# A change to a kernel

A Trainium2 kernel in raw Bass. Each change is traced through the code before it is run; then its result is given, and at the end why.

## The kernel

This version passes the check below. Parts that the changes do not touch are left out, as marked.

~~~python
import concourse.bass as bass
from concourse import mybir
from contextlib import ExitStack
F32 = mybir.dt.float32
I32 = mybir.dt.int32
ALU = mybir.AluOpType
ACT = mybir.ActivationFunctionType
AXX = mybir.AxisListType.X
P = 128
D = 32
ROW = 40
W_SRC, W_DST, W_SLO, W_DLO, W_A3, W_A32 = 0, 1, 2, 3, 4, 7
NY = 16
HEADS = 4
EH = 128
STEPS = 6
U = 4
Q = 4
# ... lines 19 to 21 left out
    def __init__(self, engine, sem, base=0):
        self.engine, self.sem, self.base, self.n = engine, sem, base, 0
# ... lines 24 to 35 left out
    k.NP = k.NB * P
# ... lines 37 to 44 left out
    k.NT = (need + body - 1) // body * body
    k.TURNS = k.NT // body
    k.BC = (k.NT + P - 1) // P
    return k
def semaphores(k, ctx, prefix=""):
# ... lines 50 to 54 left out
def rows_of(ap, p=P):
    return ap.rearrange("(b p) f -> p b f", p=p)
def spread(vector, parts=P):
    return vector.rearrange("(a f) -> a f", a=1).to_broadcast([parts, vector.shape[0]])
# ... lines 59 to 62 left out
        last = k.nc.tensor.matmul(flat[:, b * 512:(b + 1) * 512], k.zeros[:, 0:P], k.zeros[:, :],
                                  start=True, stop=True)
    last.then_inc(done, 1)
def layernorm_relu(k, step, x, h, big, small, squares_summed, scaled):
    v = k.nc.vector
    wide = [P, k.NB, D]
# ... lines 69 to 84 left out
        sb = lambda n, s, d=F32: ctx.enter_context(nc.sbuf_tensor(n, s, d))
        sem = semaphores(k, ctx)
# ... lines 87 to 102 left out
        block = ctx.enter_context(nc.Block())
# ... lines 104 to 136 left out
        def _(act):
            layernorm_root(k, act, small, squares_summed, scaled)
            act.wait_ge(pad_made, 3)
            n = Q * Q
            for s in range(2):
                view = k.edges[s].rearrange("(p c t) w -> p c (t w)", p=P, c=n)
                for c in range(n):
                    act.dma_start(view[:, c, :], pad[:, :, :].rearrange("p t w -> p (t w)")).then_inc(padded, 16)
            act.wait_ge(padded, 2 * n * 16)
# ... lines 146 to 161 left out
        def _(pe):
            pe.wait_ge(consts, 5)
            pe.wait_ge(loaded, 16 * n_loads[0])
            flip = nc.tensor.transpose
            for c in range(8):
                flip(tp[:, c // 4, c % 4 * P:c % 4 * P + P], en2_rows[:, c, :], k.ident[:, :])
            flip(tp[0:D, 2, 0:EH], en1_rows[:, :], k.ident[:, :])
            for s in range(2):
                flip(tp[0:D, 2, P + s * 96:P + s * 96 + 96], gru_rows[:, s, :], k.ident[0:96, 0:96])
            flip(tp[0:D, 3, 0:D], lin_rows[:, :], k.ident[0:D, 0:D]).then_inc(turned, 1)
# ... lines 172 to 194 left out
def place_edges(k, a):
    nc = k.nc
    T1 = k.TC + 1
    with ExitStack() as ctx:
        sb = lambda n, s, d=F32: ctx.enter_context(nc.sbuf_tensor(n, s, d))
        sem = semaphores(k, ctx)
# ... lines 201 to 209 left out
        last = sb("last", [P, 2, k.NB])
# ... lines 211 to 218 left out
        block = ctx.enter_context(nc.Block())
        @block.sync
        def _(sp):
            sp.wait_ge(cleared, 1)
            for s, name in enumerate(("src", "dst")):
                sp.dma_start(keys[:, s, 0:k.TC], a[name][0:k.TC * P].rearrange("(p t) -> p t", p=P)).then_inc(loaded, 16)
                sp.dma_start(keys[0:k.REM, s, k.TC:T1], column(a[name][k.TC * P:k.E])).then_inc(loaded, 16)
            sp.wait_ge(table, 1)
            with nc.allow_non_contiguous_dma(reason="a small table is turned"):
                sp.dma_start(k.block_dram[:, :].rearrange("s (c p) -> p s c", p=P), of_tile_i[:, :, :]).then_inc(tabled, 16)
            sp.wait_ge(tabled, 16)
            sp.dma_start(k.tile_block[0:1, :, U:U + k.BC * P], k.block_dram.rearrange("(a s) t -> a s t", a=1)).then_inc(tabled, 16)
            sp.wait_ge(tabled, 32)
        @block.gpsimd
        def _(pool):
            step = Steps(pool, numbered)
            step(nc.gpsimd.iota(tile_no[:, :], [[P, k.BC]], base=0, channel_multiplier=1,
                                allow_small_or_imprecise_dtypes=True))
        @block.tensor
        def _(pe):
            pe.wait_ge(counted, 1)
            for s in range(2):
                nc.tensor.matmul(sums[:, s, 0, 0:k.NB], k.ones[:, :], count[:, s, :], start=True, stop=True)
                done = nc.tensor.matmul(sums[:, s, 1, 0:k.NB], k.below[:, :], count[:, s, :], start=True, stop=True)
            done.then_inc(summed, 1)
        @block.vector
        def _(dve):
# ... lines 246 to 265 left out
            for s in range(2):
# ... lines 267 to 274 left out
                wide = [P, k.BC, k.NB]
# ... lines 276 to 298 left out
def sort_edges(k, a):
    nc = k.nc
    C = 11
    turns = k.TC // (2 * C)
    assert turns * 2 * C == k.TC
    with ExitStack() as ctx:
        sb = lambda n, s, d=F32: ctx.enter_context(nc.sbuf_tensor(n, s, d))
        sem = semaphores(k, ctx)
        attr3 = sb("attr3", [P, k.TC + 1, 3])
        rows = [sb(f"rows{h}", [P, C, ROW]) for h in range(2)]
        to = [sb(f"to{h}", [P, 2, C], I32) for h in range(2)]
        loaded = sem("attr3_in")
        attr_in = [sem(f"attr32_in{h}") for h in range(2)]
        packed, free, put, cleared = sem("packed"), sem("rows_free"), sem("placed"), sem("rows_cleared")
        sent = k.sent
        started = sem("scatter_started")
        block = ctx.enter_context(nc.Block())
# ... lines 316 to 318 left out
        def _(sp):
            sp.dma_start(attr3[:, 0:k.TC, :], a["edge_attr_3"][0:k.TC * P, :].rearrange("(p t) f -> p t f", p=P)).then_inc(loaded, 16)
            sp.dma_start(attr3[0:k.REM, k.TC, :], a["edge_attr_3"][k.TC * P:k.E, :]).then_inc(loaded, 16)
            sp.wait_ge(cleared, 2)
            with sp.Fori(0, turns) as i:
                for h in range(2):
                    sp.wait_ge(free, 2 * i + h + 1)
                    sp.dma_start(rows[h][:, :, W_A32:W_A32 + D],
                                 main[:, bass.ds(i * (2 * C) + h * C, C), :]).then_inc(attr_in[h], 16)
            sp.wait_ge(free, 2 * turns + 1)
            sp.dma_start(rows[0][0:k.REM, 0, W_A32:W_A32 + D], a["edge_attr_32"][k.TC * P:k.E, :]).then_inc(attr_in[0], 16)
# ... lines 330 to 365 left out
        def _(act):
            act.sem_inc(free, 2)
            with act.Fori(0, turns) as i:
                for h in range(2):
                    act.wait_ge(sent[h], EACH * i + EACH)
                    act.sem_inc(free, 1)
def read_sorted(k):
    nc = k.nc
    C = k.NT // Q // Q
    with ExitStack() as ctx:
        sb = lambda n, s, d=F32: ctx.enter_context(nc.sbuf_tensor(n, s, d))
        sem = semaphores(k, ctx)
# ... lines 378 to 385 left out
        used, steps, made, stored = sem("sorted_used"), sem("read_steps"), sem("harm_made"), sem("harm_stored")
# ... lines 387 to 389 left out
        block = ctx.enter_context(nc.Block())
        @block.sync
        def _(sp):
            with sp.Fori(0, n // 2) as i:
                for h in range(2):
                    sp.wait_ge(used, 2 * i + h + 1)
                    for s in range(2):
                        sp.dma_start(rows[s][h][:, :, :], view[s][:, bass.ds((2 * i + h) * C, C), :]).then_inc(rows_in[h], 16)
        @block.scalar
        def _(act):
            with act.Fori(0, n // 2) as i:
                for h in range(2):
                    act.wait_ge(squared, 2 * i + h + 1)
                    nc.scalar.activation(t[:, :, 0], t[:, :, 0], ACT.Sqrt).then_inc(rooted, 1)
                    act.wait_ge(made, 2 * i + h + 1)
                    act.dma_start(k.harm_dram.rearrange("p (t j) -> p t j", j=NY)[:, bass.ds((2 * i + h) * C, C), :],
                                  harm[h][:, :, :]).then_inc(stored, 16)
                    act.wait_ge(stored, (2 * i + h + 3) * 16)
# ... lines 408 to 466 left out
def project_nodes(k, name, src, rhs, width, sinks, sink, finish=None, store=None):
    nc, G = k.nc, k.G
    with ExitStack() as ctx:
        sb = lambda n, s, d=F32: ctx.enter_context(nc.sbuf_tensor(f"{name}_{n}", s, d))
        pb = lambda n, s: ctx.enter_context(nc.psum_tensor(f"{name}_{n}", s, F32))
        sem = semaphores(k, ctx, f"{name}_")
        group, flat = sb("group", [P, G, D]), sb("flat", [D, G * P])
        turned_ps, product = pb("turned_ps", [D, 1024]), pb("product", [P, 512])
        copied, turned, flattened = sem("copied"), sem("turned"), sem("flattened")
        multiplied, sunk, steps, stored = sem("multiplied"), sem("sunk"), sem("steps"), sem("stored")
        block = ctx.enter_context(nc.Block())
        @block.gpsimd
        def _(pool):
            with pool.Fori(0, k.NG) as g:
                pool.wait_ge(turned, g + 1)
                nc.gpsimd.tensor_copy(group[:, :, :], src[:, bass.ds(g * G, G), :]).then_inc(copied, 1)
        @block.tensor
        def _(pe):
            pe.sem_inc(turned, 1)
            with pe.Fori(0, k.NG) as g:
                pe.wait_ge(copied, g + 1)
                for j in range(G):
                    last = nc.tensor.transpose(turned_ps[:, j * P:(j + 1) * P], group[:, j, :], k.ident[:, :])
                last.then_inc(turned, 1)
                pe.wait_ge(flattened, g + 1)
                pe.wait_ge(sunk, g + 1)
                for j in range(G):
                    last = nc.tensor.matmul(product[:, j * width:(j + 1) * width], flat[:, j * P:(j + 1) * P],
                                            rhs, start=True, stop=True)
                last.then_inc(multiplied, 1)
        @block.scalar
        def _(act):
            act.sem_inc(multiplied, 1)
            with act.Fori(0, k.NG) as g:
                act.wait_ge(turned, g + 2)
                act.wait_ge(multiplied, g + 1)
                nc.scalar.activation(flat[:, :], turned_ps[:, 0:G * P], ACT.Copy).then_inc(flattened, 1)
        @block.vector
        def _(dve):
            step = Steps(dve, steps)
            dve.sem_inc(sunk, 1)
            taken = product[:, 0:G * width].rearrange("p (j w) -> p j w", w=width)
# ... lines 509 to 519 left out
        def _(sp):
            if store:
                sp.wait_ge(stored, 1)
                for to, what in store:
                    sp.dma_start(rows_of(to), what).then_inc(stored, 16)
                sp.wait_ge(stored, 1 + 16 * len(store))
def harmonic_table(k):
    nc, G = k.nc, k.G
    with ExitStack() as ctx:
        sb = lambda n, s, d=F32: ctx.enter_context(nc.sbuf_tensor(n, s, d))
        sem = semaphores(k, ctx)
        group, flat, wide = sb("t0_group", [P, G, D]), sb("t0_flat", [D, G * P]), sb("t0_wide", [P, 2, G, NY * D])
        turned_ps = ctx.enter_context(nc.psum_tensor("t0_turned", [D, 1024], F32))
        product = ctx.enter_context(nc.psum_tensor("t0_product", [P, 6, 512], F32))
        copied, turned, flattened = sem("t0_copied"), sem("t0_turned_s"), sem("t0_flattened")
        multiplied, taken, stored = sem("t0_multiplied"), sem("t0_taken"), sem("t0_stored")
        out = rows_of(k.harm_table)
        block = ctx.enter_context(nc.Block())
        @block.gpsimd
        def _(pool):
            with pool.Fori(0, k.NG) as g:
                pool.wait_ge(turned, g + 1)
                nc.gpsimd.tensor_copy(group[:, :, :], k.H[:, bass.ds(g * G, G), :]).then_inc(copied, 1)
        @block.tensor
        def _(pe):
            pe.sem_inc(turned, 1)
            pe.sem_inc(taken, 6)
            with pe.Fori(0, k.NG) as g:
                pe.wait_ge(copied, g + 1)
# ... lines 549 to 552 left out
                for j in range(G):
                    pe.wait_ge(taken, g * G + j + (6 if j == 0 else 1))
# ... lines 555 to 557 left out
        def _(act):
            with act.Fori(0, k.NG) as g:
                act.wait_ge(turned, g + 2)
                act.wait_ge(taken, g * G + 6)
                nc.scalar.activation(flat[:, :], turned_ps[:, 0:G * P], ACT.Copy).then_inc(flattened, 1)
        @block.vector
        def _(dve):
            dve.sem_inc(stored, 16)
            for g in range(k.NG):
                if g >= 1:
                    dve.wait_ge(stored, g * 16)
                for j in range(G):
                    dve.wait_ge(multiplied, g * G + j + 1)
                    nc.vector.tensor_copy(wide[:, g % 2, j, :], product[:, j % 6, :]).then_inc(taken, 1)
        @block.sync
        def _(sp):
            for g in range(k.NG):
                sp.wait_ge(taken, 6 + (g + 1) * G)
                sp.dma_start(out[:, g * G:(g + 1) * G, :], wide[:, g % 2, :, :]).then_inc(stored, 16)
                sp.wait_ge(stored, 16 * (g + 2))
def gather(k, pool, s, c, q, free, copied, started, index, table, into, landed, before=0):
    g = k.nc.gpsimd
    pool.wait_ge(free, c + (before + 1))
    g.tensor_copy(index[q][:, :], k.other[s][:, bass.ds(c * U, U)]).then_inc(copied, 1)
    pool.wait_ge(copied, c + (before + 1))
    pool.sem_inc(started, 1)
    for u in range(U):
        g.indirect_dma_start(into[q][:, u, :], None, table,
                             bass.IndirectOffsetOnAxis(ap=index[q][:, u:u + 1], axis=0)).then_inc(landed[q], 16)
def one_hot_away(k, s, c, hot, near):
    for u in range(U):
        last = k.nc.scalar.activation(hot[:, u, :], k.iota[:, :], ACT.Abs, bias=k.neglo[s][:, bass.ds(c * U + u, 1)])
    last.then_inc(near, 1)
# ... lines 591 to 595 left out
def harmonic_layer(k):
    nc, s = k.nc, 1
    with ExitStack() as ctx:
        sb = lambda n, sh, d=F32: ctx.enter_context(nc.sbuf_tensor(n, sh, d))
        pb = lambda n, sh: ctx.enter_context(nc.psum_tensor(n, sh, F32))
        sem = semaphores(k, ctx)
        index = [sb(f"h_index{q}", [P, U], I32) for q in range(Q)]
        got = [sb(f"h_got{q}", [P, U, NY * D]) for q in range(Q)]
        harm = [sb(f"h_harm{q}", [P, U, NY]) for q in range(Q)]
        attr = [sb(f"h_attr{q}", [P, U, D]) for q in range(Q)]
        hot = [sb(f"h_hot{q}", [P, U, P]) for q in range(Q)]
# ... lines 607 to 614 left out
        free, copied, started = sem("h_free"), sem("h_copied"), sem("h_started")
        landed, base = k.landed, k.landed_base
        loaded = [sem(f"h_loaded{q}") for q in range(Q)]
        stored = [sem(f"h_stored{q}") for q in range(Q)]
        near, made, flipped, flat = sem("h_near"), sem("h_made"), sem("h_flipped"), sem("h_flat")
# ... lines 620 to 622 left out
        block = ctx.enter_context(nc.Block())
        @block.sync
        def _(sp):
            with sp.Fori(0, k.TURNS) as i:
                for q in range(Q):
                    c = i * Q + q
                    sp.wait_ge(free, c + 1)
                    sp.dma_start(harm[q][:, :, :], k.harm_dram.rearrange("p (t j) -> p t j", j=NY)[:, bass.ds(c * U, U), :]).then_inc(loaded[q], 16)
                    sp.dma_start(attr[q][:, :, :], rows[:, bass.ds(c * U, U), W_A32:W_A32 + D]).then_inc(loaded[q], 16)
        @block.gpsimd
        def _(pool):
            with pool.Fori(0, k.TURNS) as i:
                for q in range(Q):
                    gather(k, pool, s, i * Q + q, q, free, copied, started, index, k.harm_table, got, landed)
        @block.scalar
        def _(act):
            for q in range(Q):
                act.sem_inc(stored[q], 16)
            with act.Fori(0, k.TURNS) as i:
                for q in range(Q):
# ... lines 643 to 646 left out
                    nc.scalar.activation(turned[q % 2][:, :], turned_ps[q % 2][:, :], ACT.Copy).then_inc(flat, 1)
                    act.wait_ge(near, c + 1)
                    one_hot_of(k, hot[q]).then_inc(made, 1)
                    act.wait_ge(hidden_done, c + 1)
                    act.wait_ge(stored[q], 16 * i + 16)
                    nc.scalar.activation(hidden[q][:, :], hidden_ps[q % 2][:, :], ACT.Relu, bias=k.en1_b[:, 0:1]).then_inc(hidden_made, 1)
                    act.wait_ge(hidden_made, c + 1)
                    act.dma_start(k.hid_dram[:, bass.ds(c * (U * P), U * P)], hidden[q][:, :]).then_inc(stored[q], 16)
            for q in range(Q):
                act.wait_ge(stored[q], 16 * (k.TURNS + 1))
            layernorm_root(k, act, small, squares_summed, scaled)
        @block.tensor
        def _(pe):
            pe.sem_inc(free, Q)
            zero_psum(k, sums, 4, steps)
            with pe.Fori(0, k.TURNS) as i:
                for q in range(Q):
# ... lines 664 to 671 left out
                    pe.wait_ge(made, c + 1)
# ... lines 673 to 678 left out
        def _(dve):
            v = nc.vector
            dve.sem_inc(msg_made, 2)
            with dve.Fori(0, k.TURNS) as i:
                for q in range(Q):
                    c = i * Q + q
                    dve.wait_ge(msg_made, c + 1)
                    dve.wait_ge(landed[q], i * (16 * U) + (base + 16 * U))
# ... lines 687 to 693 left out
                    v.tensor_reduce(msg[q][:, :, :].rearrange("p u o -> p (u o)"),
                                    product[q % 2][:, :, :].rearrange("p u (o j) -> p (u o) j", j=NY), AXX, ALU.add).then_inc(msg_made, 1)
# ... lines 696 to 700 left out
    k.landed_base += 1 * k.TURNS * 16 * U
def attention_tables(k):
    nc = k.nc
    with ExitStack() as ctx:
        sb = lambda n, s, d=F32: ctx.enter_context(nc.sbuf_tensor(n, s, d))
        sem = semaphores(k, ctx)
        least = sb("at_least", [P, 2])
        table = sb("at_table", [P, k.NB, D + HEADS])
        moved = sb("at_moved", [P, k.NB, HEADS])
        row = sb("at_row", [1, 2])
        ps = ctx.enter_context(nc.psum_tensor("at_ps", [P, 512], F32))
        steps, ready, turned, reduced, spread_s, stored = (sem(f"at_{n}") for n in ("steps", "ready", "turned", "reduced", "spread", "stored"))
        half = k.scores[:, :, HEADS:2 * HEADS]
        block = ctx.enter_context(nc.Block())
        @block.vector
        def _(dve):
            v = nc.vector
            step = Steps(dve, steps)
            step(v.tensor_copy(table[:, :, 0:D], k.H[:, :, :]))
            step(v.tensor_copy(table[:, :, D:D + HEADS], half))
            step(v.tensor_copy(moved[:, :, :], half))
            v.tensor_reduce(least[:, 0:1], moved[:, :, :].rearrange("p b h -> p (b h)"), AXX, ALU.min).then_inc(ready, 1)
            dve.wait_ge(turned, 1)
# ... lines 724 to 730 stand in the diff
        def _(pe):
            pe.wait_ge(ready, 1)
            nc.tensor.transpose(ps[0:1, 0:P], least[:, 0:1], k.ident[:, :]).then_inc(turned, 1)
            pe.wait_ge(reduced, 1)
            nc.tensor.matmul(ps[:, 256:257], k.ones[0:1, :], row[0:1, 0:1], start=True, stop=True).then_inc(spread_s, 1)
# ... lines 736 to 814 stand in the diff
    nc = k.nc
    with ExitStack() as ctx:
        steps = semaphores(k, ctx)("own_steps")
        own_t = ctx.enter_context(nc.sbuf_tensor("own_t", [P, k.NB, HEADS], F32))
        block = ctx.enter_context(nc.Block())
        @block.vector
        def _(dve):
            v = nc.vector
            step = Steps(dve, steps)
            wide = [P, k.NB, HEADS]
            step(v.tensor_scalar(k.own[:, :, 0:HEADS], k.scores[:, :, 0:HEADS], k.fcb[:, 0:1], None, ALU.add))
            step(v.tensor_scalar(own_t[:, :, :], k.most[:, :, :], k.least[:, 0:1], None, ALU.subtract))
            step(v.tensor_tensor(own_t[:, :, :], own_t[:, :, :], k.own[:, :, 0:HEADS], ALU.add))
            step(v.scalar_tensor_tensor(k.own[:, :, HEADS:2 * HEADS], own_t[:, :, :], 0.2, own_t[:, :, :], ALU.mult, ALU.max))
            step(v.memset(k.pooled[:, :, :], 0.0))
def attention_layer(k):
    nc, s, W = k.nc, 0, HEADS * D + HEADS
    with ExitStack() as ctx:
# ... lines 833 to 839 stand in the diff
        score = sb("a_score", [P, 2, U, HEADS])
        load = [sb(f"a_load{q}", [P, U, W]) for q in range(Q)]
# ... lines 842 to 859 stand in the diff
                act.wait_ge(scored, i * Q + (q + 1))
                nc.scalar.activation(load[q % Q][:, :, HEADS * D:W], score[:, q % 2, :, :], ACT.Exp).then_inc(powered, 1)
            def turn(i, first=False):
                for q in range(Q):
                    c = i * Q + q
                    act.wait_ge(free, c + 1)
                    one_hot_away(k, s, c, hot[q], near)
                    act.wait_ge(near, c + 1)
                    one_hot_of(k, hot[q]).then_inc(made, 1)
                    act.wait_ge(turned, c + 1)
                    nc.scalar.activation(cold[q % 2][:, :, :].rearrange("p u e -> p (u e)"), turned_ps[q % 2][:, :], ACT.Copy).then_inc(flat, 1)
                    if q >= 1 or not first:
                        power(i, q - 1)
            turn(0, first=True)
# ... lines 874 to 877 left out
        def _(pe):
            def sum_up(i, q):
                pe.wait_ge(loaded, i * Q + (q + 1))
                pe.wait_ge(added, i * Q + (q + 1))
                for u in range(U):
                    last = nc.tensor.matmul(sums[q % 2][:, u, 0:W], hot[q % Q][:, u, :], load[q % Q][:, u, :], start=True, stop=True)
                last.then_inc(free, 1)
            def turn(i, first=False):
                for q in range(Q):
                    c = i * Q + q
                    pe.wait_ge(made, c + 1)
                    for u in range(U):
                        last = nc.tensor.transpose(turned_ps[q % 2][:, u * P:(u + 1) * P], hot[q][:, u, :], k.ident[:, :])
# ... lines 891 to 893 left out
                    for u in range(U):
                        last = nc.tensor.matmul(own_ps[q % 2][:, u * 2 * HEADS:(u + 1) * 2 * HEADS], cold[q % 2][:, u, :],
                                                k.own[:, bass.ds(at[u], 1), :].rearrange("p a h -> p (a h)"), start=True, stop=True)
                    last.then_inc(owned, 1)
                    if q >= 1 or not first:
                        sum_up(i, q - 1)
            pe.sem_inc(free, Q)
            pe.sem_inc(added, 2)
            turn(0, first=True)
            with pe.Fori(1, k.TURNS) as i:
                turn(i)
            sum_up(k.TURNS - 1, Q - 1)
        @block.vector
        def _(dve):
            v = nc.vector
# ... lines 909 to 915 stand in the diff
                step(v.tensor_tensor(z, got[q][:, :, D:D + HEADS], own[:, :, 0, :], ALU.add))
                step(v.scalar_tensor_tensor(z, z, 0.2, z, ALU.mult, ALU.max))
                step(v.tensor_tensor(z, z, own[:, :, 1, :], ALU.subtract))
                step(v.tensor_scalar(z, z, 0.0, None, ALU.min))
                dve.sem_inc(scored, 1)
            def weigh(i, q):
                dve.wait_ge(powered, i * Q + (q + 1))
                p, f = load[q % Q], got[q % Q]
                for u in range(U):
                    wide = [P, HEADS, D]
                    last = v.tensor_tensor(p[:, u, 0:HEADS * D].rearrange("p (h f) -> p h f", h=HEADS),
                                           f[:, u, 0:D].unsqueeze(1).to_broadcast(wide),
                                           p[:, u, HEADS * D:W].unsqueeze(2).to_broadcast(wide), ALU.mult)
                last.then_inc(loaded, 1)
            def add(i, q):
# ... lines 931 to 934 left out
                for u in range(U):
                    to = k.pooled[:, bass.ds(at[u], 1), :].rearrange("p a w -> p (a w)")
                    step(v.tensor_tensor(to, to, sums[q % 2][:, u, 0:W], ALU.add))
                dve.sem_inc(added, 1)
            def turn(i, first=False):
                for q in range(Q):
                    rate(i, q)
                    if q >= 1 or not first:
                        weigh(i, q - 1)
                    if q >= 2 or not first:
                        add(i, q - 2)
            turn(0, first=True)
            with dve.Fori(1, k.TURNS) as i:
                turn(i)
# ... lines 949 to 955 stand in the diff
        sb = lambda n, s, d=F32: ctx.enter_context(nc.sbuf_tensor(n, s, d))
        sem = semaphores(k, ctx)
        share = sb("o_share", [P, k.NB, HEADS])
        group, flat = sb("o_group", [P, G, P]), sb("o_flat", [P, G * P])
        big, small = sb("ln_big2", [P, k.NB, D]), sb("ln_small2", [P, 2, k.NB])
        turned_ps = ctx.enter_context(nc.psum_tensor("o_turned", [P, 1024], F32))
        product = ctx.enter_context(nc.psum_tensor("o_product", [P, 512], F32))
# ... lines 963 to 965 left out
        block = ctx.enter_context(nc.Block())
        @block.vector
        def _(dve):
            v = nc.vector
            step = Steps(dve, steps)
            step(v.tensor_scalar(share[:, :, :], k.pooled[:, :, HEADS * D:HEADS * D + HEADS], 1e-30, float(HEADS), ALU.max, ALU.mult))
            step(v.reciprocal(share[:, :, :], share[:, :, :]))
            with dve.Fori(0, k.NG) as g:
                turn = step.turn(g, K)
                for j in range(G):
                    wide = [P, HEADS, D]
                    turn(v.tensor_tensor(group[:, j, :].rearrange("p (h f) -> p h f", h=HEADS),
                                         k.pooled[:, bass.ds(g * G + j, 1), 0:HEADS * D].rearrange("p a (h f) -> p (a h) f", h=HEADS),
                                         share[:, bass.ds(g * G + j, 1), :].rearrange("p a h -> p (a h)").unsqueeze(2).to_broadcast(wide), ALU.mult))
# ... lines 980 to 988 left out
        def _(pe):
            with pe.Fori(0, k.NG) as g:
                pe.wait_ge(ready, g + 1)
                for j in range(G):
                    last = nc.tensor.transpose(turned_ps[:, j * P:(j + 1) * P], group[:, j, :], k.ident[:, :])
                last.then_inc(turned, 1)
                pe.wait_ge(flattened, g + 1)
                for j in range(G):
                    last = nc.tensor.matmul(product[:, j * D:(j + 1) * D], flat[:, j * P:(j + 1) * P], k.w1[:, :], start=True, stop=True)
                last.then_inc(multiplied, 1)
        @block.scalar
        def _(act):
            with act.Fori(0, k.NG) as g:
                act.wait_ge(turned, g + 1)
                nc.scalar.activation(flat[:, :], turned_ps[:, 0:G * P], ACT.Copy).then_inc(flattened, 1)
            layernorm_root(k, act, small, squares_summed, scaled)
def node_networks(k):
    nc, G = k.nc, k.G
    half = G * P // 2
    with ExitStack() as ctx:
        sb = lambda n, s, d=F32: ctx.enter_context(nc.sbuf_tensor(n, s, d))
        sem = semaphores(k, ctx)
# ... lines 1011 to 1016 left out
        copied, turned, flattened, first_done, first_made, second_done, steps, stored = (
            sem(f"n_{n}") for n in ("copied", "turned_s", "flattened", "first_done", "first_made", "second_done", "steps", "stored"))
        block = ctx.enter_context(nc.Block())
        @block.gpsimd
        def _(pool):
            with pool.Fori(0, k.NG) as g:
                pool.wait_ge(turned, g + 1)
                nc.gpsimd.tensor_copy(group[:, :, :], k.H[:, bass.ds(g * G, G), :]).then_inc(copied, 1)
        @block.tensor
        def _(pe):
            pe.sem_inc(turned, 1)
            pe.sem_inc(steps, 2)
            with pe.Fori(0, k.NG) as g:
                pe.wait_ge(copied, g + 1)
# ... lines 1031 to 1047 left out
        def _(act):
            with act.Fori(0, k.NG) as g:
                act.wait_ge(turned, g + 2)
                nc.scalar.activation(flat[:, :], turned_ps[:, 0:G * P], ACT.Copy).then_inc(flattened, 1)
                act.wait_ge(first_done, g + 1)
                for n in range(2):
                    last = nc.scalar.activation(inner[:, n, :].rearrange("p (m e) -> p m e", m=2), inner_ps[:, n, :, 0:half],
                                                ACT.Relu, bias=k.b2in[:, n:n + 1])
                last.then_inc(first_made, 1)
        @block.vector
        def _(dve):
            with dve.Fori(0, k.NG) as g:
                dve.wait_ge(second_done, g + 1)
                for n, to in enumerate((k.first, second)):
                    nc.vector.tensor_tensor(to[:, bass.ds(g * G, G), :], outer_ps[:, n, 0:G * D].rearrange("p (j f) -> p j f", f=D),
                                            k.b2out[:, n, :].unsqueeze(1).to_broadcast([P, G, D]), ALU.add).then_inc(steps, 1)
        @block.sync
        def _(sp):
            sp.wait_ge(steps, 2 * k.NG + 2)
            sp.dma_start(rows_of(k.second_table), second[:, :, :]).then_inc(stored, 16)
            sp.wait_ge(stored, 16)
def gating_layer(k):
    nc, W = k.nc, 2 * D
    HALF = U // 2
    with ExitStack() as ctx:
        sb = lambda n, sh, d=F32: ctx.enter_context(nc.sbuf_tensor(n, sh, d))
        pb = lambda n, sh: ctx.enter_context(nc.psum_tensor(n, sh, F32))
        sem = semaphores(k, ctx)
        index = [sb(f"g_index{q}", [P, U], I32) for q in range(Q)]
        got = [sb(f"g_got{q}", [P, U, D]) for q in range(Q)]
        attr = [sb(f"g_attr{q}", [P, U, D]) for q in range(Q)]
        hot = [sb(f"g_hot{q}", [P, U, P]) for q in range(Q)]
# ... lines 1080 to 1087 left out
        free, copied, started = sem("g_free"), sem("g_copied"), sem("g_started")
        landed, base = k.landed, k.landed_base
        loaded = [sem(f"g_loaded{q}") for q in range(Q)]
        fetched = [sem(f"g_fetched{q}") for q in range(Q)]
        stored = [sem(f"g_stored{q}") for q in range(Q)]
        near, made, squashed, gated_s, steps = (sem(f"g_{n}") for n in ("near", "made", "squashed", "gated_s", "steps"))
# ... lines 1094 to 1096 left out
        block = ctx.enter_context(nc.Block())
        @block.sync
        def _(sp):
            def put(s, i, q):
                sp.wait_ge(biased, (i * Q + q) * HALF + (s * chunks + 2) * HALF)
                sp.dma_start(k.weight_dram[q][:, bass.ds(i * (U * D * D) + s * (HALF * D * D), HALF * D * D)],
                             weight[q][:, :, :].rearrange("p u w -> p (u w)")).then_inc(stored[q], 16)
            for s in range(2):
                rows = k.edges[s].rearrange("(p t) w -> p t w", p=P)
                first = s * chunks
                def turn(i, opening=False):
                    for q in range(Q):
                        c = i * Q + q
                        sp.wait_ge(free, c + (first + 1))
                        sp.dma_start(attr[q][:, :, :], rows[:, bass.ds(c * U, U), W_A32:W_A32 + D]).then_inc(loaded[q], 16)
                        sp.dma_start(hidden[q][:, :], k.hid_dram[:, bass.ds(c * (U * P) + s * (HALF * P), HALF * P)]).then_inc(fetched[q], 16)
# ... lines 1113 to 1121 left out
            for q in range(Q):
                sp.wait_ge(stored[q], 16 * (2 * k.TURNS + 1))
        @block.gpsimd
        def _(pool):
            for s in range(2):
                with pool.Fori(0, k.TURNS) as i:
                    for q in range(Q):
                        gather(k, pool, s, i * Q + q, q, free, copied, started, index, k.second_table, got, landed, s * chunks)
# ... lines 1130 to 1144 left out
        def _(pe):
            pe.sem_inc(free, Q)
            for s in range(2):
                first = s * chunks
# ... lines 1149 to 1166 left out
        def _(dve):
            v = nc.vector
            def add(s, i, q):
# ... lines 1170 to 1173 left out
                for u in range(U):
                    to = total[:, bass.ds(at[u], 1), :].rearrange("p a w -> p (a w)")
# ... lines 1176 to 1212 left out
def edge_conditioned_layer(k, out):
# ... lines 1214 to 1219 left out
    with ExitStack() as ctx:
        sb = lambda n, sh, d=F32: ctx.enter_context(nc.sbuf_tensor(n, sh, d))
        sem = semaphores(k, ctx)
        index = [sb(f"e_index{h}", [P, 2 * U], I32) for h in range(2)]
        got = [sb(f"e_got{q}", [P, U, D]) for q in range(Q)]
        weight = [sb(f"e_weight{q}", [P, U, WIDE]) for q in range(Q)]
        hot = [sb(f"e_hot{q}", [P, U, P]) for q in range(Q)]
# ... lines 1227 to 1231 left out
        landed, base = k.landed_last, 0
        loaded = [sem(f"e_loaded{q}") for q in range(Q)]
        copied, started = sem("e_copied"), sem("e_started")
        near, made, scaled_a, scaled_b, msg_made, reached, folded, free = (
            sem(f"e_{n}") for n in ("near", "made", "scaled_a", "scaled_b", "msg_made", "reached", "folded", "free"))
# ... lines 1237 to 1242 left out
        block = ctx.enter_context(nc.Block())
        n_out = out.shape[0]
        @block.sync
        def _(sp):
            with sp.Fori(0, STEPS) as r:
                with sp.Fori(0, k.TURNS) as i:
                    for q in range(Q):
# ... lines 1250 to 1252 left out
                        sp.dma_start(weight[q][:, :, :].rearrange("p u w -> p (u w)"),
                                     k.weight_dram[q][:, bass.ds(i * (U * WIDE), U * WIDE)]).then_inc(loaded[q], 16)
            sp.wait_ge(cleared, 1)
            sp.dma_start(rows_of(out[0:(k.NB - 1) * P, :]), k.X[:, 0:k.NB - 1, :]).then_inc(t_stored, 16)
# ... lines 1257 to 1259 left out
        def _(pool):
            g_ = nc.gpsimd
            def fill(h, t):
                g_.tensor_copy(index[h][:, :], k.other[s][:, bass.ds(t, 2 * U)]).then_inc(copied, 1)
            def turn(r, i, opening=False):
                for q in range(Q):
# ... lines 1266 to 1268 left out
                    pool.wait_ge(copied, r * (2 * k.TURNS + 1) + i * 2 + (q // 2 + 1))
                    pool.sem_inc(started, 1)
                    for u in range(U):
                        at = q % 2 * U + u
                        g_.indirect_dma_start(got[q][:, u, :], None, k.round_table,
                                              bass.IndirectOffsetOnAxis(ap=index[q // 2][:, at:at + 1], axis=0)).then_inc(landed[q], 16)
                    if q == 0:
                        if opening:
                            pool.wait_ge(scaled_b, r * chunks + Q)
                        else:
                            for other in (2, 3):
                                pool.wait_ge(landed[other], done)
                        pool.sem_inc(passed, 1)
                        fill(1, i * (Q * U) + 2 * U)
                    if q == 2:
                        for other in (0, 1):
                            pool.wait_ge(landed[other], done + 16 * U)
                        pool.sem_inc(passed, 1)
                        fill(0, i * (Q * U) + Q * U)
            with pool.Fori(0, STEPS) as r:
# ... lines 1289 to 1295 left out
                pool.wait_ge(copied, (r + 1) * (2 * k.TURNS + 1))
        @block.scalar
        def _(act):
            a_ = nc.scalar
            act.dma_start(rows_of(k.round_table), k.H[:, :, :]).then_inc(t_stored, 16)
            with act.Fori(0, STEPS) as r:
                with act.Fori(0, k.TURNS) as i:
                    for q in range(Q):
# ... lines 1304 to 1306 left out
                        act.wait_ge(near, r * chunks + c + 1)
                        one_hot_of(k, hot[q]).then_inc(made, 1)
                with act.Fori(0, k.NG) as g:
                    n = r * k.NG + g
                    act.wait_ge(r_turned, n + 1)
                    a_.activation(both_flat[:, :], node_ps[0][0:W, 0:G * P], ACT.Copy).then_inc(r_flat, 1)
# ... lines 1313 to 1317 left out
                act.dma_start(rows_of(k.round_table), k.H[:, :, :]).then_inc(t_stored, 16)
        @block.tensor
        def _(pe):
            t_ = nc.tensor
            def gather_up(r, i, q):
                n = r * chunks + i * Q + q
                pe.wait_ge(made, n + 1)
# ... lines 1325 to 1371 left out
        def _(dve):
            v = nc.vector
            def scale(q, a, b, done):
                w = weight[q][:, a:b, :].rearrange("p u (i o) -> p (u i) o", o=D)
                x = got[q][:, a:b, :].rearrange("p u i -> p (u i)").unsqueeze(2).to_broadcast([P, (b - a) * D, D])
                v.tensor_tensor(w, w, x, ALU.mult).then_inc(done, 1)
            def fold(r, i, q):
                n = r * chunks + i * Q + q
                dve.wait_ge(reached, n + (Q + 1))
                v.tensor_reduce(msg[q][:, 0:V, :], node_ps[q % 2][:, 0:V * FOLD].rearrange("p (u i o) -> p u o i", u=V, o=D),
                                AXX, ALU.add).then_inc(folded, 1)
            def turn(r, i, opening=False):
                for q in range(Q):
                    n = r * chunks + i * Q + q
                    dve.wait_ge(loaded[q], (r * k.TURNS + i) * 16 + 16)
                    dve.wait_ge(landed[q], (r * k.TURNS + i) * (16 * U) + (base + 16 * U))
# ... lines 1388 to 1395 left out
                    v.tensor_reduce(msg[q][:, V, :], weight[q][:, V, :].rearrange("p (i o) -> p o i", o=D), AXX, ALU.add).then_inc(msg_made, 1)
# ... lines 1397 to 1400 left out
            with dve.Fori(0, STEPS) as r:
# ... lines 1402 to 1407 left out
                with dve.Fori(0, k.NG) as g:
# ... lines 1409 to 1411 left out
                    wide = [P, G, D]
                    z = both[:, :, 0:D]
                    total = sums[:, bass.ds(g * (G * D), G * D)].rearrange("p (j f) -> p j f", f=D)
                    step(v.tensor_tensor(z, total, k.conv_b[:, :].unsqueeze(1).to_broadcast(wide), ALU.add))
# ... lines 1416 to 1418 left out
                    v.tensor_tensor(gates[:, :, :], node_ps[1][:, 0:G * P].rearrange("p (j f) -> p j f", f=P),
                                    k.gate_b[:, :].unsqueeze(1).to_broadcast([P, G, P]), ALU.add).then_inc(r_gated, 1)
                    dve.wait_ge(r_squashed, n + 1)
                    reset, update = gates[:, :, 0:D], gates[:, :, D:2 * D]
                    step(v.tensor_tensor(fresh[:, :, :], reset, gates[:, :, 3 * D:4 * D], ALU.mult))
# ... lines 1424 to 1427 left out
                    step(v.tensor_tensor(z, z, update, ALU.mult))
                    step(v.tensor_tensor(k.H[:, at, :], z, fresh[:, :, :], ALU.add))
                    assert step.n == RK
            v.tensor_tensor(k.X[:, :, :], k.X[:, :, :], k.H[:, :, :], ALU.add).then_inc(cleared, 1)
def build(nc, a, out):
    k = shapes(a["x"].shape[0], a["src"].shape[0])
    k.nc = nc
    dram = lambda n, s, d=F32: nc.dram_tensor(n, s, d).ap()
    k.edges = [dram(f"edges_by_{n}", [P * k.NT, ROW]) for n in ("src", "dst")]
# ... lines 1437 to 1444 stand in the diff
    k.hid_dram = dram("edge_hidden", [EH, k.NT * P])
    with ExitStack() as ctx:
        sb = lambda n, s, d=F32: ctx.enter_context(nc.sbuf_tensor(n, s, d))
        k.X = sb("X", [P, k.NB, D])
        k.H = sb("H", [P, k.NB, D])
        k.iota, k.ident, k.ones, k.below = (sb(n, [P, P]) for n in ("iota", "ident", "ones", "below"))
        k.zeros = sb("zeros", [P, 512])
# ... lines 1452 to 1458 left out
        k.tile_block = sb("tile_block", [1, 2, U + k.BC * P], I32)
        k.landed = [ctx.enter_context(nc.semaphore(f"landed{q}")) for q in range(Q)]
        k.landed_last = [ctx.enter_context(nc.semaphore(f"landed_last{q}")) for q in range(Q)]
        k.sent = [ctx.enter_context(nc.semaphore(f"sent{h}")) for h in range(2)]
        k.landed_base = 0
        load_and_prepare(k, a)
        k.other = [sb(f"other{s}", [P, k.NT + 2 * U], I32) for s in range(2)]
        k.neglo = [sb(f"neglo{s}", [P, k.NT]) for s in range(2)]
# ... lines 1467 to 1474 left out
        with ExitStack() as inner:
            k.scores, k.most, k.own, k.pooled = (
                inner.enter_context(nc.sbuf_tensor(n, [P, k.NB, w], F32))
                for n, w in (("scores", 2 * HEADS), ("most", HEADS), ("own", 2 * HEADS), ("pooled", HEADS * D + HEADS)))
            k.least = inner.enter_context(nc.sbuf_tensor("least", [P, 1], F32))
# ... lines 1480 to 1486 left out
        with ExitStack() as inner:
            k.first = inner.enter_context(nc.sbuf_tensor("first", [P, k.NB, D], F32))
# ... lines 1489 to 1506 left out
~~~

## The check

Each version is built for the chip and then run in the instruction-level simulator with its race detector on. The run must end, and the outputs must be finite and agree with the reference within bounds. A version can fail by a data race, a semaphore race, a deadlock, NaN or inf, wrong values, a read of memory that it has not written, or a refusal by the build. The simulator fills memory that was never written with NaN and refuses most reads of bytes that still belong to an earlier tile.

## Change 1, to the kernel above

~~~diff
--- before.py
+++ after.py
@@ -724,7 +724,6 @@
             v.tensor_reduce(row[:, 0:1], ps[0:1, 0:P], AXX, ALU.min).then_inc(reduced, 1)
             dve.wait_ge(spread_s, 1)
             step(v.tensor_scalar(k.least[:, 0:1], ps[:, 256:257], -1.0, 1.0, ALU.mult, ALU.add))
-            step(v.tensor_scalar(moved[:, :, :], moved[:, :, :], k.least[:, 0:1], None, ALU.add))
             step(v.memset(k.most[:, :, :], 0.0))
             dve.sem_inc(ready, 1)
         @block.tensor
@@ -736,79 +735,116 @@
         @block.sync
         def _(sp):
             sp.wait_ge(ready, 2)
-            sp.dma_start(rows_of(k.far_table), moved[:, :, :]).then_inc(stored, 16)
             sp.dma_start(rows_of(k.near_table), table[:, :, :]).then_inc(stored, 16)
-            sp.wait_ge(stored, 32)
+            sp.wait_ge(stored, 16)
 def attention_maxima(k):
     nc, s = k.nc, 0
+    HALF, PAIRS, F = U // 2, 2, D + HEADS
     with ExitStack() as ctx:
         sb = lambda n, sh, d=F32: ctx.enter_context(nc.sbuf_tensor(n, sh, d))
+        pb = lambda n, sh: ctx.enter_context(nc.psum_tensor(n, sh, F32))
         sem = semaphores(k, ctx)
         index = [sb(f"m_index{q}", [P, U], I32) for q in range(Q)]
-        got = [sb(f"m_got{q}", [P, U, HEADS]) for q in range(Q)]
+        got = [sb(f"m_got{q}", [P, U, F]) for q in range(Q)]
         hot = [sb(f"m_hot{q}", [P, U, P]) for q in range(Q)]
-        diag = [sb(f"m_diag{h}", [P, U, HEADS, P]) for h in range(2)]
+        diag = [sb(f"m_diag{h}", [P, HALF, HEADS, P]) for h in range(4)]
+        moved = sb("m_moved", [P, 2, U, HEADS])
         best = [sb(f"m_best{h}", [P, U * HEADS]) for h in range(2)]
-        spread_ps = [ctx.enter_context(nc.psum_tensor(f"m_spread{h}", [P, U, HEADS * P], F32)) for h in range(2)]
-        free, copied, started = sem("m_free"), sem("m_copied"), sem("m_started")
+        spread_ps = [pb(f"m_spread{h}", [P, HALF, HEADS * P]) for h in range(2)]
+        ident_ps = pb("m_ident", [P, 512])
+        copied, started, ident_made = sem("m_copied"), sem("m_started"), sem("m_ident_made")
         landed, base = k.landed, k.landed_base
-        near, made, diag_made, spread_s, taken, kept = (sem(f"m_{n}") for n in ("near", "made", "diag_made", "spread", "taken", "kept"))
+        stored = [sem(f"m_stored{q}") for q in range(Q)]
+        near, made, shifted, diag_made, spread_s, taken, kept = (sem(f"m_{n}") for n in ("near", "made", "shifted", "diag_made", "spread", "taken", "kept"))
         block = ctx.enter_context(nc.Block())
+        @block.sync
+        def _(sp):
+            with sp.Fori(0, k.TURNS) as i:
+                for q in range(Q):
+                    c = i * Q + q
+                    sp.wait_ge(landed[q], i * (16 * U) + (base + 16 * U))
+                    sp.dma_start(k.near_rows[:, bass.ds(c * (U * F), U * F)],
+                                 got[q][:, :, :].rearrange("p u f -> p (u f)")).then_inc(stored[q], 16)
+            for q in range(Q):
+                sp.wait_ge(stored[q], 16 * (k.TURNS + 1))
         @block.gpsimd
         def _(pool):
+            for q in range(Q):
+                pool.sem_inc(stored[q], 16)
             with pool.Fori(0, k.TURNS) as i:
                 for q in range(Q):
-                    gather(k, pool, s, i * Q + q, q, free, copied, started, index, k.far_table, got, landed)
+                    pool.wait_ge(stored[q], 16 * i + 16)
+                    pool.sem_inc(started, 1)
+                    gather(k, pool, s, i * Q + q, q, shifted, copied, started, index, k.near_table, got, landed)
         @block.scalar
         def _(act):
+            nc.scalar.activation(ident_ps[:, 0:P], k.ident[:, :], ACT.Copy).then_inc(ident_made, 1)
             with act.Fori(0, k.TURNS) as i:
                 for q in range(Q):
                     c = i * Q + q
-                    act.wait_ge(free, c + 1)
+                    act.wait_ge(spread_s, c * PAIRS + PAIRS)
                     one_hot_away(k, s, c, hot[q], near)
                     act.wait_ge(near, c + 1)
                     one_hot_of(k, hot[q]).then_inc(made, 1)
         @block.tensor
         def _(pe):
-            pe.sem_inc(free, Q)
+            pe.sem_inc(spread_s, Q * PAIRS)
             with pe.Fori(0, k.TURNS) as i:
                 for q in range(Q):
                     c = i * Q + q
                     pe.wait_ge(made, c + 1)
-                    pe.wait_ge(diag_made, c + 1)
-                    pe.wait_ge(taken, c + 1)
-                    for u in range(U):
-                        last = nc.tensor.matmul(spread_ps[q % 2][:, u, :], hot[q][:, u, :],
-                                                diag[q % 2][:, u, :, :].rearrange("p h e -> p (h e)"), start=True, stop=True)
-                    last.then_inc(free, 1)
+                    for h in range(PAIRS):
+                        pe.wait_ge(diag_made, c * PAIRS + (h + 1))
+                        pe.wait_ge(taken, c * PAIRS + (h + 1))
+                        for u in range(HALF):
+                            last = nc.tensor.matmul(spread_ps[h][:, u, :], hot[q][:, h * HALF + u, :],
+                                                    diag[q % 2 * PAIRS + h][:, u, :, :].rearrange("p h e -> p (h e)"), start=True, stop=True)
+                        last.then_inc(spread_s, 1)
         @block.vector
         def _(dve):
             v = nc.vector
+            wide = [P, HALF * HEADS, P]
+            def shift(i, q):
+                v.tensor_scalar(moved[:, q % 2, :, :], got[q][:, :, D:F], k.least[:, 0:1], None, ALU.add).then_inc(shifted, 1)
+            def spread(i, q, h):
+                dve.wait_ge(shifted, i * Q + (Q + q + 1))
+                v.tensor_tensor(diag[q % 2 * PAIRS + h][:, :, :, :].rearrange("p u h e -> p (u h) e"),
+                                ident_ps[:, 0:P].unsqueeze(1).to_broadcast(wide),
+                                moved[:, q % 2, h * HALF:(h + 1) * HALF, :].rearrange("p u h -> p (u h)").unsqueeze(2).to_broadcast(wide),
+                                ALU.mult).then_inc(diag_made, 1)
+            def take(i, q, h):
+                c = i * Q + q
+                dve.wait_ge(spread_s, c * PAIRS + (Q * PAIRS + h + 1))
+                v.tensor_reduce(best[q % 2][:, h * HALF * HEADS:(h + 1) * HALF * HEADS],
+                                spread_ps[h][:, :, :].rearrange("p u (h e) -> p (u h) e", h=HEADS), AXX, ALU.max).then_inc(taken, 1)
             def keep(i, q):
-                c, half = i * Q + q, q % 2
-                dve.wait_ge(free, c + 1 + Q)
-                v.tensor_reduce(best[half][:, :], spread_ps[half][:, :, :].rearrange("p u (h e) -> p (u h) e", h=HEADS),
-                                AXX, ALU.max).then_inc(taken, 1)
+                c = i * Q + q
                 at = blocks_of(k, dve, s, c)
-                dve.wait_ge(taken, c + 3)
+                dve.wait_ge(taken, c * PAIRS + 2 * PAIRS)
                 for u in range(U):
                     to = k.most[:, bass.ds(at[u], 1), :].rearrange("p a h -> p (a h)")
-                    v.tensor_tensor(to, to, best[half][:, u * HEADS:(u + 1) * HEADS], ALU.max).then_inc(kept, 1)
+                    v.tensor_tensor(to, to, best[q % 2][:, u * HEADS:(u + 1) * HEADS], ALU.max).then_inc(kept, 1)
                     dve.wait_ge(kept, c * U + (u + 1))
             def turn(i, first=False):
                 for q in range(Q):
+                    before = (i, q - 1) if q >= 1 else (i - 1, Q - 1)
+                    some = q >= 1 or not first
                     dve.wait_ge(landed[q], i * (16 * U) + (base + 16 * U))
-                    wide = [P, U * HEADS, P]
-                    v.tensor_tensor(diag[q % 2][:, :, :, :].rearrange("p u h e -> p (u h) e"),
-                                    k.ident[:, :].unsqueeze(1).to_broadcast(wide),
-                                    got[q][:, :, :].rearrange("p u h -> p (u h)").unsqueeze(2).to_broadcast(wide),
-                                    ALU.mult).then_inc(diag_made, 1)
-                    if q >= 1 or not first:
-                        keep(i, q - 1)
-            dve.sem_inc(taken, 2)
+                    shift(i, q)
+                    for h in range(PAIRS):
+                        if some:
+                            take(*before, h)
+                        spread(i, q, h)
+                    if some:
+                        keep(*before)
+            dve.sem_inc(taken, PAIRS)
+            dve.sem_inc(shifted, Q)
+            dve.wait_ge(ident_made, 1)
             turn(0, first=True)
             with dve.Fori(1, k.TURNS) as i:
                 turn(i)
+            for h in range(PAIRS):
+                take(k.TURNS - 1, Q - 1, h)
             keep(k.TURNS - 1, Q - 1)
     k.landed_base += 1 * k.TURNS * 16 * U
 def attention_scores(k):
@@ -833,7 +869,6 @@
         sb = lambda n, sh, d=F32: ctx.enter_context(nc.sbuf_tensor(n, sh, d))
         pb = lambda n, sh: ctx.enter_context(nc.psum_tensor(n, sh, F32))
         sem = semaphores(k, ctx)
-        index = [sb(f"a_index{q}", [P, U], I32) for q in range(Q)]
         got = [sb(f"a_got{q}", [P, U, D + HEADS]) for q in range(Q)]
         hot = [sb(f"a_hot{q}", [P, U, P]) for q in range(Q)]
         cold = [sb(f"a_cold{h}", [P, U, P]) for h in range(2)]
@@ -842,18 +877,21 @@
         turned_ps = [pb(f"a_turned_ps{h}", [P, U * P]) for h in range(2)]
         own_ps = [pb(f"a_own_ps{h}", [P, 512]) for h in range(2)]
         sums = [pb(f"a_sums{h}", [P, U, 256]) for h in range(2)]
-        free, copied, started = sem("a_free"), sem("a_copied"), sem("a_started")
-        landed, base = k.landed, k.landed_base
+        free = sem("a_free")
+        fetched = [sem(f"a_fetched{q}") for q in range(Q)]
         near, made, turned, flat, owned, steps, summed = (
             sem(f"a_{n}") for n in ("near", "made", "turned", "flat", "owned", "steps", "summed"))
         scored, powered, loaded, added = (sem(f"a_{n}") for n in ("scored", "powered", "loaded", "added"))
         K = 4
         block = ctx.enter_context(nc.Block())
-        @block.gpsimd
-        def _(pool):
-            with pool.Fori(0, k.TURNS) as i:
-                for q in range(Q):
-                    gather(k, pool, s, i * Q + q, q, free, copied, started, index, k.near_table, got, landed)
+        @block.sync
+        def _(sp):
+            with sp.Fori(0, k.TURNS) as i:
+                for q in range(Q):
+                    c = i * Q + q
+                    sp.wait_ge(free, c + 1)
+                    sp.dma_start(got[q][:, :, :].rearrange("p u f -> p (u f)"),
+                                 k.near_rows[:, bass.ds(c * (U * (D + HEADS)), U * (D + HEADS))]).then_inc(fetched[q], 16)
         @block.scalar
         def _(act):
             def power(i, q):
@@ -909,7 +947,7 @@
             def rate(i, q):
                 c = i * Q + q
                 step = Steps(dve, steps, c * K)
-                dve.wait_ge(landed[q], i * (16 * U) + (base + 16 * U))
+                dve.wait_ge(fetched[q], 16 * i + 16)
                 dve.wait_ge(owned, c + 1)
                 own = own_ps[q % 2][:, 0:U * 2 * HEADS].rearrange("p (u t h) -> p u t h", t=2, h=HEADS)
                 z = score[:, q % 2, :, :]
@@ -949,7 +987,6 @@
             weigh(k.TURNS - 1, Q - 1)
             add(k.TURNS - 1, Q - 2)
             add(k.TURNS - 1, Q - 1)
-    k.landed_base += 1 * k.TURNS * 16 * U
 def attention_output(k):
     nc, G = k.nc, k.G
     with ExitStack() as ctx:
@@ -1437,8 +1474,8 @@
     k.harm_dram = dram("harmonics", [P, k.NT * NY])
     k.block_dram = dram("tile_blocks", [2, k.BC * P], I32)
     k.harm_table = dram("harmonic_table", [k.NP, NY * D])
-    k.far_table = dram("far_table", [k.NP, HEADS])
     k.near_table = dram("near_table", [k.NP, D + HEADS])
+    k.near_rows = dram("near_rows", [P, k.NT * (D + HEADS)])
     k.second_table = dram("second_table", [k.NP, D])
     k.round_table = dram("round_table", [k.NP, D])
     k.weight_dram = [dram(f"edge_weights{q}", [P, k.NT // Q * D * D]) for q in range(Q)]
~~~

### Trace

1. The diff, in order.
 - `attention_tables`: the in-place shift of `moved` and the store to `far_table` go. `stored` is awaited at 16.
 - `attention_maxima`: `got` widens to F=36, `diag` becomes four half buffers, and `moved` [P,2,U,4] is added. `spread_ps` becomes two pairs of banks, with `ident_ps` beside them. New semaphores are `stored[q]`, `shifted` and `ident_made`, and `free` goes. Sync now stores `got` to `near_rows`.
 - `attention_layer`: the gather and `index` go, sync loads `near_rows`, `fetched[q]` replaces `landed[q]`, and one `landed_base` addition goes.
 - `build`: `far_table` goes and `near_rows` [P, NT*36] comes.

2. Tables. Does the sync store still see finished data? `step(v.memset(k.most...))` precedes `dve.sem_inc(ready, 1)`, and sync waits for `ready` 2. The first unit came from the min reduce. One DMA gives 16, and `sp.wait_ge(stored, 16)` matches. The step counter is a running object, so dropping one call shifts both sides together. `near_table` columns 32..35 hold `half`, the same values that `moved` held before the shift.

3. Shapes and operands.
 - The gather writes `into[q][:, u, :]`, 36 wide, from a table 36 wide.
 - `shift` reads `got[q][:, :, 32:36]`, [P,4,4], and writes `moved[:, q % 2]`, also [P,4,4]. Its scalar is `k.least` [P,1], written in the earlier block.
 - `spread` has output [P,8,128], ident [P,128] broadcast over 8, and moved [P,8] broadcast over 128. It has one PSUM tensor input and one SBUF input, inside the Trainium skill's limit on its PSUM page of one PSUM tensor input per VectorE instruction.
 - The matmul's rhs is 4*128=512 fp32, one bank.
 - `take` reduces [P,8,128] into 8 columns of `best`: h=0 gives 0..7, h=1 gives 8..15.
 All are consistent.

4. PSUM. Each `spread_ps` is 2*512*4=4096 bytes, two banks, and `ident_ps` is 2048 bytes, one bank. That totals five banks, against eight before. Can TensorE write where VectorE reads? For c=1, h=0, PE waits for `taken` 3. The initial 2 plus take(0,0) gives 3, so that read has ended. For c=1, h=1 it needs 4, which is take(0,1). VectorE meanwhile touches the other pair or `ident_ps`. ScalarE writes `ident_ps` once as fp32, and `dve.wait_ge(ident_made, 1)` precedes every read of it. No conflict arises.

5. `spread_s` starts at 8.
 - take(0,0) waits 0+8+0+1=9, the first matmul pair. take(0,1) waits 10.
 - ScalarE at c=4 waits 10 before rewriting `hot[0]`, which is both pairs of c=0.
 - At c=0..3 it waits 2, 4, 6, 8, all met by the initial 8.
 - At the last chunk c=N-1, take waits 2(N-1)+9 and +10, and the total reached is 8+2N. These agree.

6. Is `diag` overwritten while PE reads it? At c=2, h=0, the target is `diag[0]`, read by matmul (0,0). Just before, take(1,0) waited 2+8+1=11, which comes after matmuls (0,0), (0,1) and (1,0). TensorE page order plus that count covers it. At q=0 of turn i, `before` is (i-1,3), so c=4i-1, and its take covers `diag[0]`'s user c=4i-2. At c=1, `diag[2]` and `diag[3]` are fresh.

7. `moved` and same-engine read-after-write. The VectorE page warns that a following operation can read stale data. `spread` waits for `shifted` at i*4+4+q+1, and the value after shift(c) is 4+c+1, so the wait covers it. Reuse at c=2 overwrites `moved[:,0]`, read by spread(0,*). take(0,1) ran in turn c=1 after its matmul, which had waited for `diag_made` 2. Those reads are therefore complete.

8. `best` and `keep`. keep(0) waits for `taken` 4, which is 2+2. keep(c) needs 2c+4, exactly take(c,1). take(2) rewrites `best[0]`, and keep(0) waited for every `kept`. Its `k.most` updates are serial through `kept`. At the tail, both takes and then keep run for the last chunk, so none is skipped.

9. The gather gate. Pool first adds 16 to each `stored[q]` and waits 16i+16. At i=0 that is its own increment. At i=1 it needs 32, so the store of turn 0 has finished reading `got[q]`. Then `gather` waits `shifted >= c+1`. For c=4 that is 5, from initial 4 plus shift(0), so VectorE's read of `got[0]` is also finished. Is `index[0]` free? shift(0) came after `landed[0]` reached base+64, so all four indirect DMAs are complete. The copy may overwrite it.

10. Can `landed[q]` be met by mixed increments, now that sync and VectorE both wait on it? Turn i+1's gathers start only after store i, which follows sync's wait, and after shift(i), which follows VectorE's wait. Both waiters have passed before the next increment. The four DMAs of one chunk share the semaphore, but only the full 64 is awaited, as the DMA page demands. `stored[q]` likewise has one store in flight, since store i+1 needs gathers that waited for store i. The doubled `sem_inc(started, 1)` has no waiter among the printed lines.

11. Could there be a cycle? Pool c=0..3 needs only initial credits. VectorE c=0 does shift, spread 0, spread 1. PE needs `made` 1, and ScalarE needs `spread_s` 2, already given. VectorE c=1 shifts, then take(0,0) waits on a matmul whose diag is made and whose `taken` 1 is met. Matmul (0,1) needs `taken` 2, the initial credit. In a middle trip c=5, take(4,0) needs matmul (4,0), whose needs are `made` 5, which needs `spread_s` 10 from matmul (0,1), `diag_made` 9, done in turn 4, and `taken` 9, reached as 2+7 at take(3,0). That take ran before spread(4,0). Nothing waits on its own successor.

12. `near_rows`. Chunk c covers columns 144c to 144c+143 in both blocks. Sync ends the first block with `stored[q] >= 16*(TURNS+1)`, initial 16 plus every store, so all bytes have landed before the next block loads them. The layout [p, (u f)] is the same on both sides, and each chunk is written whole before it is read.

13. `attention_layer`. Sync at c=4 waits for `free` 5, which is sum_up(0). That followed `loaded` 1, the end of weigh(0), which itself follows rate(0) on VectorE. Both readers of `got[0]` are done. `fetched[q]` is awaited at 16i+16 with one load in flight, and rate's wait is before that free. First trip: free starts at 4, so loads 0..3 go at once. The last load is awaited by the last rate.

14. Base count. Only harmonic, maxima and gating now raise `landed`, and `attention_layer` no longer adds to `landed_base`, so gating's base equals the real value. A leftover addition would have hung; the removed line `k.landed_base += 1 * k.TURNS * 16 * U` closes this.

15. Space and leftovers. `diag` stays 16384 bytes. `got` grows 256 to 2304 and `moved` adds 128, about 2.1 KiB per partition. The total cannot be formed because NB and NT are not printed. Values: k.least makes every moved score at least 1, and the zero entries of the product lose the max, as before. Index `i - 1` in a loop starting at 1 yields c=4i-1, the value the old q=-1 form gave.

16. Weighing. No fault was found. The riskiest new access is sync's DMA read of `got[q]` beside the next gather into it, closed by `pool.wait_ge(stored[q], 16 * i + 16)` together with the `shifted` gate. Remaining doubt lies in the unseen space total and in the left-out helpers. The forecast is a pass.

Verdict before the run: it passes the check (chance of passing: 88 in 100).

### Result

The version passed the check. It also gave the right result on a Trainium2 chip.

## Why change 1 passed

A near version failed with a data race:

~~~text
RaceCondition: Single-core race (core 0)
WRITE(m_hot0) without proper synchronization with prior op READ(m_hot0) which is PE instruction #3855, but this WRITE is only synchronized with PE instructions through #3854.
Prior Instruction I-2780 :  PE Matmult wait:S[m_taken]>=R[PE_tmp_2776] out=[dt.float32@m_spread0_set:[[1024, 128], [1, 512]]] in=[dt.float32@m_diag0_set:[[1024, 128], [1, 512]], dt.float32@m_hot0_set:[[512, 128], [1, 128]]] start_tensor_calc=True stop_tensor_calc=True tile_size=(128, 128) tile_position=(0, 0) 
[cut]
~~~

From that version to this one (the hunks that bear on the fault; 4 others are left out):

~~~diff
--- before.py
+++ after.py
@@ -783,5 +783,5 @@
                 for q in range(Q):
                     c = i * Q + q
-                    act.wait_ge(free, c + 1)
+                    act.wait_ge(spread_s, c * PAIRS + PAIRS)
                     one_hot_away(k, s, c, hot[q], near)
                     act.wait_ge(near, c + 1)
@@ -789,5 +789,5 @@
         @block.tensor
         def _(pe):
-            pe.sem_inc(free, Q)
+            pe.sem_inc(spread_s, Q * PAIRS)
             with pe.Fori(0, k.TURNS) as i:
                 for q in range(Q):
@@ -801,5 +801,4 @@
                                                     diag[q % 2 * PAIRS + h][:, u, :, :].rearrange("p h e -> p (h e)"), start=True, stop=True)
                         last.then_inc(spread_s, 1)
-                    pe.sem_inc(free, 1)
         @block.vector
         def _(dve):
@@ -816,5 +815,5 @@
             def take(i, q, h):
                 c = i * Q + q
-                dve.wait_ge(spread_s, c * PAIRS + (h + 1))
+                dve.wait_ge(spread_s, c * PAIRS + (Q * PAIRS + h + 1))
                 v.tensor_reduce(best[q % 2][:, h * HALF * HEADS:(h + 1) * HALF * HEADS],
                                 spread_ps[h][:, :, :].rearrange("p u (h e) -> p (u h) e", h=HEADS), AXX, ALU.max).then_inc(taken, 1)
~~~

The easiest place to break is the reuse of `hot[q]`. ScalarE rewrites `hot[0]` at c=4 while the c=0 matmuls may still be reading it.

This version holds because ScalarE runs `act.wait_ge(spread_s, c * PAIRS + PAIRS)`. At c=4 that is 10, the 8 initial credits plus both matmul pairs of c=0. Each of those increments is attached to a matmul by `last.then_inc(spread_s, 1)`.

The near version waited on `free`, raised by a standalone `pe.sem_inc(free, 1)` after the matmuls. The rule comes from the Trainium skill's PSUM page. A sequencer-only increment waits for earlier instructions to be dispatched, not completed, while an increment attached to the engine instruction fires on completion.

The message fits. It names a write of `m_hot0` against the read by PE instruction #3855 (I-2780, an h=0 matmul into `m_spread0`), with synchronization reaching only #3854. The writer is not printed. It is likely the `ACT.Abs` activation in `one_hot_away`, which follows the wait.

`pe.sem_inc(spread_s, Q * PAIRS)` supplies the opening credits, and `take` adds `Q * PAIRS` to stay aligned.

Against the kernel before the change, the gather moved from `free` to `shifted`, whose later increments are attached to VectorE's read of `got[q]`. The old `free` was attached to the last matmul, and that kernel passed. What gated the gather in the near version is not printed.

The trace in hindsight. The forecast was right.

Step 5 decided it. The wait at c=4 is 4*2+2=10, which is 8 credits plus two pairs, so both matmul pairs reading `hot[0]` are covered. The step gave the count but did not say that the increments are attached to the matmuls, which is exactly what the near version lacked. Step 9 closed the matching gate on `got` and `index` through `shifted`.

Step 16 ranked the DMA read of `got[q]` as riskiest, whereas the near run broke at `hot`.

Step 2 rested on the step counter, whose class is mostly left out. Step 15 left the space total open. The build and the check settle the space doubt, and the separate chip run gave the right result.

To carry over. When a semaphore frees a buffer that matmuls read, check that its increment is attached to the last reading matmul, to a later one, or to an instruction behind a wait for one of them, rather than issued as a standalone `sem_inc` with no such wait or drain before it. If initial credits move to that semaphore, recount every wait on it.
